# A change to a kernel

A Trainium2 kernel in Tile for eight cores. Each change is traced through the code before it is run; then its result is given, and at the end why.

## The kernel

This version passes the check below. Lines that stand in the diff are not repeated here, as marked.

~~~python
import numpy as np
import ml_dtypes
import concourse.bass as bass
from concourse import mybir
from concourse.kernels.custom_comms.mesh import tile_mesh_allgather_device, tile_mesh_alltoall_device
F32 = mybir.dt.float32
BF = mybir.dt.bfloat16
I32 = mybir.dt.int32
A = mybir.ActivationFunctionType
O = mybir.AluOpType
X = mybir.AxisListType.X
SH = ("core_a", "core_b", "hbm")
GROUPS = [list(range(8))]
# ... lines 14 to 20 stand in the diff
    row = (SH, None)
    vec = (SH,)
    return {
        "L0_attn_Wq": col, "L0_attn_Wk": col, "L0_attn_Wv": col, "L0_attn_Wa": col,
        "L0_attn_Wb": col, "L0_attn_Wg": col,
# ... lines 26 to 34 stand in the diff
    c = {}
    c["ident"] = (i == j) * 1.0
    def ref(b):
        return (i < 32 * b) * 1.0 + ((i // 32) == b) * 0.5
    for b in range(4):
        c["m%d" % b] = ((i <= j) * 1.0 - ref(b)) * (j < 32 * (b + 1))
    c["mD"] = (i < 32 * (j // 32)) * 1.0 + ((i // 32) == (j // 32)) * 0.5 - (i <= j) * 1.0
    c["mS"] = -((i <= j) * 1.0)
    last = ((i >= 96) * 1.0) + 0.0 * j
# ... lines 44 to 58 stand in the diff
    out = outs[0]
    x = ins["L0_attn_x"]
    cst_d = nc.inline_tensor(_consts(), name="cst")
    lt = np.zeros((128, 8, 8), np.float32)
    for e in range(8):
        lt[:, e, :e] = 1.0
    lt_d = nc.inline_tensor(lt.reshape(128, 64), name="ltm")
    vS = nc.dram_tensor("fb_v", [T, 256], BF)
    laS = nc.dram_tensor("fb_la", [T, 256], BF)
    bS_ = nc.dram_tensor("fb_b", [T, 2], F32)
    oS_ = nc.dram_tensor("fb_o", [T, 256], F32)
    from contextlib import ExitStack
    es = ExitStack()
    P1 = es.enter_context(tc.tile_pool(name="p1", bufs=1))
    PW = es.enter_context(tc.tile_pool(name="pw", bufs=2))
    PP = es.enter_context(tc.tile_pool(name="pp", bufs=1, space=bass.MemoryType.PSUM))
    def psA(shape, dt=F32, name="pa"):
        return PP.tile(shape, dt, name=name, tag="A", bufs=4)
# ... lines 77 to 85 stand in the diff
    xs = [fin_slot([128, 4, 256], BF, "xs") for _ in range(4)]
# ... lines 87 to 124 stand in the diff
    sy.dma_start(out=gwn[:], in_=ins["L0_ffn_gate_w"][:, :])
    gbb = P1.tile([128, 8], BF, name="gbb")
    sy.dma_start(out=gbb[:], in_=ins["L0_ffn_gate_bias"][:].unsqueeze(0).broadcast_to([128, 8]))
    ltm = P1.tile([128, 8, 8], F32, name="ltm")
    sy.dma_start(out=ltm[:], in_=lt_d[:, :].rearrange("p (a b) -> p a b", a=8))
    pid = sy.partition_id()
    xm = P1.tile([128, 2, 256], BF, name="xm")
# ... lines 132 to 143 stand in the diff
    def lnstats(st, mu, rs, lo, hi, n, eps, tag):
        w = hi - lo
        a = PW.tile([128, 16], F32, name="lna", tag="lna" + tag)
        b = PW.tile([128, 16], F32, name="lnb", tag="lnb" + tag)
        v.tensor_tensor(a[:, :w], st[:, lo:hi, 1], st[:, lo:hi, 4], O.subtract)
        v.tensor_tensor(mu[:, lo:hi], st[:, lo:hi, 1], st[:, lo:hi, 4], O.add)
        v.tensor_scalar(mu[:, lo:hi], mu[:, lo:hi], 0.5, None, O.mult)
        v.scalar_tensor_tensor(a[:, :w], a[:, :w], 0.25, a[:, :w], O.mult, O.mult)
        v.tensor_tensor(b[:, :w], st[:, lo:hi, 2], st[:, lo:hi, 5], O.add)
# ... lines 153 to 284 stand in the diff
    def run(n, src, which, readers):
# ... lines 286 to 307 stand in the diff
            if n:
                sh = PW.tile([128, 2, 128], BF, name="sh%d" % which, bufs=2)
                v.tensor_tensor(sh[:], state[which][:], Hd[n][:].rearrange("p (h d) -> p h d", h=2), O.mult)
            for h in range(2):
                te.matmul(px[:, h, :], Ks[n][:, h, :], iv[:, 3, h * 128:(h + 1) * 128], start=True, stop=(n == 0))
                if n:
                    te.matmul(px[:, h, :], ident, sh[:, h, :], start=False, stop=True)
            xb = PW.tile([128, 2, 128], BF, name="xb%d" % which, bufs=3)
# ... lines 316 to 359 stand in the diff
    def post(q, os_):
        stv = ost[:].rearrange("p n h s -> p (n h) s")
        muv = omu[:].rearrange("p n h -> p (n h)")
        rsv = ors[:].rearrange("p n h -> p (n h)")
        lnstats(stv, muv, rsv, 8 * q, 8 * q + 8, 128, LN_EPS * S2, "o")
        for n2 in range(2):
            pt = psB([128, 2, 2, 128], BF, name="pot")
            for j in range(2):
                n = 4 * q + 2 * n2 + j
                on = PW.tile([128, 2, 128], BF, name="on", bufs=3)
                for h in range(2):
                    v.tensor_scalar(on[:, h, :], os_[n][:, h, :], omu[:, n, h:h + 1], ors[:, n, h:h + 1], O.subtract, O.mult)
                    te.transpose(pt[:, j, h, :], on[:, h, :], ident)
# ... lines 373 to 436 stand in the diff
        sy.dma_start(out=vS[0:t1, :].rearrange("(n p) c -> p n c", p=128), in_=vt[:, 0:h1, :])
        sy.dma_start(out=laS[0:t1, :].rearrange("(n p) c -> p n c", p=128), in_=la[:, 0:h1, :])
        sy.dma_start(out=bS_[:, :].rearrange("(n p) c -> p n c", p=128), in_=bt[:])
        big = fin_slot([128, 512], F32, "fbig")
        idf = big[:, 0:128]
        Sf = big[:, 128:384]
        kc = big[:, 384:388]
# ... lines 444 to 450 stand in the diff
            ar, er = r1[:, 0:256], r1[:, 256:512]
            kr, wr = r2[:, 0:256], r2[:, 256:512]
            sy.dma_start(out=vl[:, 0, :], in_=vS[bass.ds(t, 1), :])
            sy.dma_start(out=vl[:, 1, :], in_=laS[bass.ds(t, 1), :])
            sy.dma_start(out=br[:], in_=bS_[bass.ds(t, 1), :])
            v.tensor_copy(kc[:, 0:2], kT[:, :, bass.ds(t, 1)].rearrange("p h o -> p (h o)"))
            v.tensor_copy(kc[:, 2:4], qT[:, :, bass.ds(t, 1)].rearrange("p h o -> p (h o)"))
            s.activation(ar, vl[:, 1, :], A.Exp, scale=-1.0)
            pa = psA([128, 512], name="fpa")
            po = psB([128, 512], name="fpo")
            for h in range(2):
                hs = slice(h * 128, (h + 1) * 128)
                te.matmul(pa[0:1, hs], kc[:, h:h + 1], Sf[:, hs], start=True, stop=True)
                te.matmul(pa[0:1, 256 + h * 128:384 + h * 128], kc[:, h:h + 1], idf, start=True, stop=True)
            v.tensor_tensor(er, vl[:, 0, :], pa[0:1, 0:256], O.subtract)
            v.tensor_copy(kr, pa[0:1, 256:512])
            for h in range(2):
                hs = slice(h * 128, (h + 1) * 128)
                v.tensor_scalar(wr[:, hs], er[:, hs], br[:, h:h + 1], None, O.mult)
            te.matmul(po[:, 0:256], onesf[0:1, :], ar, start=True, stop=True)
            for h in range(2):
                hs = slice(h * 128, (h + 1) * 128)
                te.matmul(po[:, 256 + h * 128:384 + h * 128], kr[:, hs], wr[:, hs], start=True, stop=True)
            v.tensor_tensor(Sf, Sf, po[:, 0:256], O.mult)
            v.tensor_tensor(Sf, Sf, po[:, 256:512], O.add)
            pq = psA([128, 512], name="fpq")
            for h in range(2):
                hs = slice(h * 128, (h + 1) * 128)
                te.matmul(pq[0:1, hs], kc[:, 2 + h:3 + h], Sf[:, hs], start=True, stop=True)
            orow = PW.tile([1, 256], F32, name="for", tag="iv", bufs=3)
            v.tensor_copy(orow[:], pq[0:1, 0:256])
            sy.dma_start(out=oS_[bass.ds(t, 1), :], in_=orow[:])
        for n in range(h0, h1):
            o32 = PW.tile([128, 2, 128], F32, name="fo32", tag="iv", bufs=3)
            sy.dma_start(out=o32[:], in_=oS_[n * 128:(n + 1) * 128, :].rearrange("p (h d) -> p h d", h=2))
            mv = PW.tile([128, 2, 6], F32, name="mv", bufs=1)
            fm = PW.tile([128, 2], F32, name="fm", bufs=1)
            fr = PW.tile([128, 2], F32, name="fr", bufs=1)
            for h in range(2):
                v.bn_stats(mv[:, h, :], o32[:, h, :])
            lnstats(mv, fm, fr, 0, 2, 128, LN_EPS * S2, "f")
            pt = psA([128, 2, 128], name="fpt")
# ... lines 493 to 505 stand in the diff
        m2 = PW.tile([128, 1], F32, name="m2")
        r2 = PW.tile([128, 1], F32, name="r2")
        v.bn_stats(st2[:, 0, :], x1[:])
        lnstats(st2, m2, r2, 0, 1, 256, LN_EPS, "y")
        xn2 = PW.tile([128, 256], BF, name="xn2", bufs=1)
        v.tensor_scalar(xn2[:], x1[:], m2[:, 0:1], r2[:, 0:1], O.subtract, O.mult)
        pt = psB([128, 2, 128], BF, name="px2")
        for k in range(2):
            te.transpose(pt[:, k, :], xn2[:, k * 128:(k + 1) * 128], ident)
        xT2 = PW.tile([128, 2, 128], BF, name="xT2", bufs=1)
        v.tensor_copy(xT2[:], pt[:])
        pr = psB([128, 8], name="prt")
# ... lines 518 to 524 stand in the diff
        c1 = PW.tile([128, 8, 8], F32, name="c1", bufs=1)
        c2 = PW.tile([128, 8, 8], F32, name="c2", bufs=1)
        sf = sb[:].unsqueeze(1).broadcast_to([128, 8, 8])
        se = sb[:].unsqueeze(2).broadcast_to([128, 8, 8])
        v.tensor_tensor(c1[:], sf, se, O.is_gt)
        v.tensor_tensor(c2[:], sf, se, O.is_equal)
        v.tensor_tensor(c2[:], c2[:], ltm[:], O.mult)
        v.tensor_tensor(c1[:], c1[:], c2[:], O.add)
        rk = PW.tile([128, 8], F32, name="rk")
        v.tensor_reduce(rk[:], c1[:], X, O.add)
        v.scalar_tensor_tensor(sc[:], rk[:], 1.5, sc[:], O.is_lt, O.mult)
        ws = PW.tile([128, 1], F32, name="ws")
        v.tensor_reduce(ws[:], sc[:], X, O.add)
        v.reciprocal(ws[:], ws[:])
        we = PW.tile([128, 8], BF, name="we")
        v.tensor_scalar(we[:], sc[:], ws[:, 0:1], None, O.mult)
        wb = fin_slot([128, 8, 128], BF, "web")
        for e4 in range(2):
            pw = psB([128, 4, 128], name="pwe")
            for e in range(4):
                te.matmul(pw[:, e, :], we[:, e4 * 4 + e:e4 * 4 + e + 1].broadcast_to([128, 128]), ident, start=True, stop=True)
            s.copy(wb[:, e4 * 4:e4 * 4 + 4, :], pw[:])
        xw = PW.tile([128, 8, 2, 128], BF, name="xw", tag="w5", bufs=3)
        for k in range(2):
            v.tensor_tensor(xw[:, :, k, :], xT2[:, k, :].unsqueeze(1).broadcast_to([128, 8, 128]), wb[:], O.mult)
        hT = PW.tile([88, 20, 128], BF, name="hT", tag="w5", bufs=3)
        for grp in [4, 0, 1, 2, 3]:
            pg = psB([88, 4, 128], name="pfg")
            pu = psB([88, 4, 128], name="pfu")
            for c in range(4):
                for k in range(2):
                    if grp == 4:
                        gc, uc, xu = 36 + c, 32 + c, xT2[:, k, :]
# ... lines 558 to 607 stand in the diff
~~~

## The check

Each version is built for the chip and then run in the instruction-level simulator with its race detector on. The run must end, and the outputs must be finite and agree with the reference within bounds. A version can fail by a data race, a semaphore race, a deadlock, NaN or inf, wrong values, a read of memory that it has not written, or a refusal by the build. The simulator fills memory that was never written with NaN and refuses most reads of bytes that still belong to an earlier tile. Tile gives a tile its slot at its first write; tiles of one tag take their slots in the order in which the code first writes them, while other ready work may be reordered; a deadlock over slots is found when the kernel is built. The race detector takes semaphore waits and drains, with what follows from them, as order. Queue order serves between TensorE's matmuls and transposes, except in the row-tile case below; on another engine it does not order a compute instruction's write after an earlier compute instruction's read, whatever the distance. It also counts as data races, when nothing orders them, two engines on one PSUM bank and 32-partition quadrant, reads included; two matmuls from different row tiles of one tiling mode into one bank and quadrant; and two Pool instructions in which different Q7 cores both read or both write the same 16 partitions, the cores being counted from each operand's start partition. A wait on an engine's compute instruction covers its earlier compute instructions. Most reads of SBUF or PSUM bytes last written under another tensor's name are refused, padding included.

## Change 1, to the kernel above

~~~diff
--- before.py
+++ after.py
@@ -14,7 +14,8 @@
 T, HID, D, NT = 2048, 256, 128, 16
 S2 = 2.0 ** -7
 LN_EPS = 1e-5
-RANGE_LIMIT = 152.0
+FIN_LIMIT = 2.0 ** 110
+GROW_LIMIT = 2.0 ** 57
 TOL2 = 2.0 ** -18
 def input_shard_spec():
     col = (None, SH)
@@ -26,9 +27,10 @@
         "L0_attn_ba": vec, "L0_attn_bb": vec,
         "L0_attn_qconv_w": row, "L0_attn_kconv_w": row, "L0_attn_vconv_w": row,
         "L0_attn_qconv_b": vec, "L0_attn_kconv_b": vec, "L0_attn_vconv_b": vec,
+        "L0_ffn_up_w": (SH, None, None), "L0_ffn_down_w": (SH, None, None),
+        "L0_ffn_shared_gw": row, "L0_ffn_shared_dw": ("hbm", ("core_a", "core_b")),
     }
-CONSTS = ["ident", "m0", "m1", "m2", "m3", "mD", "mS", "mSp", "mH", "mHp", "sh", "corner", "e0",
-          "maskk", "E0", "E1"]
+CONSTS = ["ident", "m0", "m1", "m2", "m3", "mD", "mS", "mSp", "mH", "mHp", "e0", "masks", "maskk"]
 def _consts():
     i = np.arange(128)[:, None]
     j = np.arange(128)[None, :]
@@ -44,15 +46,9 @@
     c["mSp"] = -0.5 * last
     c["mH"] = -(((i < 96) * 1.0) + 0.5 * (i >= 96)) + 0.0 * j
     c["mHp"] = -0.5 * last
-    c["sh"] = -((i == j - 1) * 1.0)
-    c["corner"] = -(((i == 127) & (j == 0)) * 1.0)
     c["e0"] = (i == 0) * 1.0 + 0.0 * j
+    c["masks"] = (i < j) * 1.0
     c["maskk"] = (i <= j) * 1.0
-    e = np.zeros((128, 256))
-    for p in range(128):
-        e[p, 60 + p // 32] = 1.0
-    c["E0"] = e[:, :128]
-    c["E1"] = e[:, 128:]
     return np.concatenate([c[k] for k in CONSTS], axis=1).astype(ml_dtypes.bfloat16)
 def kernel(tc, ins, outs):
     nc = tc.nc
@@ -77,9 +73,17 @@
     def psB(shape, dt=F32, name="pb"):
         return PP.tile(shape, dt, name=name, tag="B", bufs=4)
     v, s, g, te, sy = nc.vector, nc.scalar, nc.gpsimd, nc.tensor, nc.sync
-    def const(name):
+    last_tab = [None]
+    order = mybir.DependencyInfo(mybir.DependencyClass.NoSync, mybir.DependencyReason.SCHED_ONLY)
+    def act(*a, **k):
+        r = s.activation(*a, **k)
+        if last_tab[0] is not None:
+            tc.add_manual_dep(r.ins, last_tab[0], order, reason="table phase order")
+        last_tab[0] = r.ins.name
+        return r
+    def const(name, n=1):
         k = CONSTS.index(name)
-        return cst[:, k * 128:(k + 1) * 128]
+        return cst[:, k * 128:(k + n) * 128]
     NF = 8
     def fin_slot(shape, dt, name):
         return PW.tile(shape, dt, name=name, tag="fin", bufs=NF)
@@ -87,38 +91,43 @@
     xr = x[0].rearrange("(n p) c -> p n c", p=128)
     cst = P1.tile([128, len(CONSTS) * 128], BF, name="cst")
     sy.dma_start(out=xs[0][:], in_=xr[:, 0:4, :])
-    sy.dma_start(out=cst[:], in_=cst_d[:, :])
     def loadw(name):
-        t = P1.tile([128, 2, 256], BF, name=name) if name in ("Wa", "Wg") else fin_slot([128, 2, 256], BF, name)
+        t = P1.tile([128, 2, 256], BF, name=name)
         sy.dma_start(out=t[:], in_=ins["L0_attn_" + name][:, :].rearrange("(k p) n -> p k n", p=128))
         return t
-    cw = {}
-    for q in "kvq":
-        t = P1.tile([128, 2, 4], BF, name="cw" + q)
-        g.dma_start(out=t[:], in_=ins["L0_attn_%sconv_w" % q][:, :].rearrange("(h p) k -> p h k", p=128))
-        cw[q] = t
-    Wa = loadw("Wa")
-    Wk = loadw("Wk")
-    for i in range(1, 4):
-        sy.dma_start(out=xs[i][:], in_=xr[:, 4 * i:4 * i + 4, :])
-    Wv = loadw("Wv")
-    Wq = loadw("Wq")
-    Wg = loadw("Wg")
-    W = {"k": Wk, "v": Wv, "q": Wq}
-    Wb = P1.tile([128, 2, 2], BF, name="Wb")
-    g.dma_start(out=Wb[:], in_=ins["L0_attn_Wb"][:, :].rearrange("(k p) n -> p k n", p=128))
     rows = P1.tile([128, 3, 256], BF, name="rows")
     g.memset(rows[:], 0.0)
-    g.dma_start(out=rows[0:1, 0, :], in_=ins["L0_attn_ba"][:].unsqueeze(0))
-    g.dma_start(out=rows[0:1, 1, :], in_=ins["L0_attn_vconv_b"][:].unsqueeze(0))
-    g.dma_start(out=rows[0:1, 2, 0:2], in_=ins["L0_attn_bb"][:].unsqueeze(0))
+    Wa = loadw("Wa")
+    s.dma_start(out=cst[:, 0:128], in_=cst_d[:, 0:128])
+    s.dma_start(out=rows[0:1, 0, :], in_=ins["L0_attn_ba"][:].unsqueeze(0))
+    s.dma_start(out=cst[:, 128:], in_=cst_d[:, 128:])
+    cw16 = P1.tile([128, 3, 2, 4], BF, name="cw16")
+    for i, q in enumerate("kqv"):
+        s.dma_start(out=cw16[:, i], in_=ins["L0_attn_%sconv_w" % q][:, :].rearrange("(h p) k -> p h k", p=128))
+    W = {}
+    W["k"] = loadw("Wk")
+    W["q"] = loadw("Wq")
+    sy.dma_start(out=xs[1][:], in_=xr[:, 4:8, :])
+    W["v"] = loadw("Wv")
+    Wg = loadw("Wg")
+    for i in range(2, 4):
+        sy.dma_start(out=xs[i][:], in_=xr[:, 4 * i:4 * i + 4, :])
     cb16 = P1.tile([128, 6], BF, name="cb16")
-    g.dma_start(out=cb16[:, 0:2], in_=ins["L0_attn_kconv_b"][:].rearrange("(h p) -> p h", p=128))
-    g.dma_start(out=cb16[:, 2:4], in_=ins["L0_attn_qconv_b"][:].rearrange("(h p) -> p h", p=128))
+    s.dma_start(out=cb16[:, 0:2], in_=ins["L0_attn_kconv_b"][:].rearrange("(h p) -> p h", p=128))
+    s.dma_start(out=cb16[:, 2:4], in_=ins["L0_attn_qconv_b"][:].rearrange("(h p) -> p h", p=128))
+    s.dma_start(out=rows[0:1, 1, :], in_=ins["L0_attn_vconv_b"][:].unsqueeze(0))
+    s.dma_start(out=rows[0:1, 2, 0:2], in_=ins["L0_attn_bb"][:].unsqueeze(0))
+    Wb = P1.tile([128, 2, 2], BF, name="Wb")
+    s.dma_start(out=Wb[:], in_=ins["L0_attn_Wb"][:, :].rearrange("(k p) n -> p k n", p=128))
     g.dma_start(out=cb16[:, 4:5], in_=ins["L0_attn_ln_g"][:].unsqueeze(1))
     g.dma_start(out=cb16[:, 5:6], in_=ins["L0_attn_ln_b"][:].unsqueeze(1))
-    cb = P1.tile([128, 6], F32, name="cb")
-    g.tensor_copy(cb[:], cb16[:])
+    upn = PW.tile([88, 5, 256], BF, name="upn", tag="w5", bufs=3)
+    sy.dma_start(out=upn[:, 0:4, :], in_=ins["L0_ffn_up_w"][0].rearrange("(q p) c -> p q c", p=88))
+    sy.dma_start(out=upn[:, 4, :], in_=ins["L0_ffn_shared_gw"][:, :])
+    dnn = PW.tile([128, 5, 88], BF, name="dnn", tag="w5", bufs=3)
+    sy.dma_start(out=dnn[:, 0:4, :].rearrange("p (n q) h -> p n (q h)", n=2),
+                 in_=ins["L0_ffn_down_w"][0].rearrange("(n p) h -> p n h", p=128))
+    sy.dma_start(out=dnn[:, 4, :], in_=ins["L0_ffn_shared_dw"][:, :])
     Wo = P1.tile([128, 16, 256], BF, name="Wo")
     sy.dma_start(out=Wo[:], in_=ins["L0_attn_Wo"][:, :].rearrange("(k p) n -> p k n", p=128))
     gwn = P1.tile([8, 256], BF, name="gwn")
@@ -132,12 +141,11 @@
     for hf in range(2):
         sy.dma_start(out=xm[:, hf, :], in_=x[0][bass.ds(pid * 128 + hf * 1024, 128), :])
     ident = const("ident")
-    onesb = P1.tile([128, 128], BF, name="onesb")
-    g.memset(onesb[:], 1.0)
     epst = P1.tile([128, 2], F32, name="epst")
     g.memset(epst[:], -0.5)
-    xnT = P1.tile([128, 2, 3 + T], BF, name="xnT")
-    g.memset(xnT[:, :, 0:3], 0.0)
+    onesf = P1.tile([128, 128], F32, name="onesf")
+    g.memset(onesf[:], 1.0)
+    xnT = P1.tile([128, 2, T], BF, name="xnT")
     st = P1.tile([128, NT, 6], F32, name="st")
     mu = P1.tile([128, NT], F32, name="mu")
     rs = P1.tile([128, NT], F32, name="rs")
@@ -153,132 +161,137 @@
         v.scalar_tensor_tensor(b[:, :w], b[:, :w], 1.0 / n, a[:, :w], O.mult, O.add)
         v.tensor_scalar(b[:, :w], b[:, :w], eps, None, O.add)
         g.tensor_tensor(rs[:, lo:hi], b[:, :w], epst[:, 0:1].broadcast_to([128, w]), O.pow)
-    for q in range(4):
+    def ln1(q):
         for n in range(4 * q, 4 * q + 4):
             v.bn_stats(st[:, n, :], xs[q][:, n % 4, :])
         lnstats(st, mu, rs, 4 * q, 4 * q + 4, 256, LN_EPS, "x")
         pt = psA([128, 2, 512], BF, name="pxt")
         for n in range(4 * q, 4 * q + 4):
-            xn = PW.tile([128, 256], BF, name="xn", bufs=4)
+            xn = PW.tile([128, 256], BF, name="xn", bufs=3)
             v.tensor_scalar(xn[:], xs[q][:, n % 4, :], mu[:, n:n + 1], rs[:, n:n + 1], O.subtract, O.mult)
             for k in range(2):
                 te.transpose(pt[:, k, (n % 4) * 128:(n % 4 + 1) * 128], xn[:, k * 128:(k + 1) * 128], ident)
-        s.copy(xnT[:, :, 3 + 512 * q:3 + 512 * (q + 1)], pt[:])
+        s.copy(xnT[:, :, 512 * q:512 * (q + 1)], pt[:])
     def xT(k, t0, n):
-        return xnT[:, k, 3 + t0:3 + t0 + n]
-    Wc = {}
-    for q in "kvq":
-        cwf = PW.tile([128, 2, 4], F32, name="cwf", bufs=3)
-        g.tensor_copy(cwf[:], cw[q][:])
-        Wc[q] = P1.tile([128, 4, 2, 256], BF, name="Wc" + q)
-        wb = fin_slot([128, 4, 256], BF, "wbs")
-        for i in range(4):
-            pw = psB([128, 256], name="pwb")
-            for h in range(2):
-                dg = PW.tile([128, 128], BF, name="dg", bufs=3)
-                g.tensor_scalar(dg[:], ident, cwf[:, h, i:i + 1], None, O.mult)
-                te.matmul(pw[:, h * 128:(h + 1) * 128], onesb[:], dg[:], start=True, stop=True)
-            s.copy(wb[:, i, :], pw[:])
-        for i in range(4):
-            v.tensor_tensor(Wc[q][:, i, :, :], W[q][:], wb[:, i, :].unsqueeze(1).broadcast_to([128, 2, 256]), O.mult)
+        return xnT[:, k, t0:t0 + n]
     la = P1.tile([128, NT, 256], BF, name="la")
-    kT = P1.tile([128, 2, T + 1], BF, name="kT")
+    kT = P1.tile([128, 2, T], BF, name="kT")
     qT = P1.tile([128, 2, T], BF, name="qT")
     gT = P1.tile([128, 2, T], BF, name="gT")
     vt = P1.tile([128, NT, 256], BF, name="vt")
     bt = P1.tile([128, NT, 2], F32, name="bt")
-    ogT = P1.tile([128, NT, 2, 128], BF, name="ogT")
-    g.memset(kT[:, :, T:T + 1], 0.0)
-    e0 = const("e0")
-    onesf = P1.tile([128, 128], F32, name="onesf")
-    g.memset(onesf[:], 1.0)
-    pb_ = psB([128, NT, 2], name="pbeta")
-    for n in range(NT):
-        te.matmul(pb_[:, n, :], xT(0, n * 128, 128), Wb[:, 0, :], start=True, stop=False)
-        te.matmul(pb_[:, n, :], xT(1, n * 128, 128), Wb[:, 1, :], start=False, stop=False)
-        te.matmul(pb_[:, n, :], const("e0"), rows[:, 2, 0:2], start=False, stop=True)
-    s.activation(bt[:], pb_[:], A.Exp, scale=-1.0)
-    v.tensor_scalar(bt[:], bt[:], 1.0, None, O.add)
-    v.reciprocal(bt[:], bt[:])
-    v.tensor_scalar(bt[:], bt[:], S2, None, O.mult)
-    Fin, Fout, Hd = {}, {}, {}
-    def decay(n):
-        pz = psA([128, 256], name="pza")
-        te.matmul(pz[:], xT(0, n * 128, 128), Wa[:, 0, :], start=True, stop=False)
-        te.matmul(pz[:], xT(1, n * 128, 128), Wa[:, 1, :], start=False, stop=False)
-        te.matmul(pz[:], const("e0"), rows[:, 0, :], start=False, stop=True)
-        ez = PW.tile([128, 256], F32, name="ez")
-        s.activation(ez[:], pz[:], A.Exp, scale=-1.0)
-        g.tensor_scalar(ez[:], ez[:], 2.0 ** 63, None, O.min)
-        s.activation(la[:, n, :], ez[:], A.Ln, bias=1.0)
+    ogs = [P1.tile([128, 8, 256], BF, name="og0"), P1.tile([128, 8, 260], BF, name="og1")]
+    rn = P1.tile([128, 44], F32, name="rn")
+    def og(n):
+        return ogs[n // 8][:, n % 8, 0:256].rearrange("p (h t) -> p h t", h=2)
+    cwf = P1.tile([128, 3, 2, 4], F32, name="cwf")
+    cb = P1.tile([128, 6], F32, name="cb")
+    dg = P1.tile([128, 3, 2, 4, 128], BF, name="dg")
+    def diags():
+        v.tensor_copy(cwf[:], cw16[:])
+        for i in range(3):
+            for h in range(2):
+                for t in range(4):
+                    v.tensor_scalar(dg[:, i, h, t, :], ident, cwf[:, i, h, t:t + 1], None, O.mult)
+        g.tensor_copy(cb[:], cb16[:])
+    def decay(n2):
+        pz = psA([128, 2, 256], name="pza")
+        for j in range(2):
+            n = 2 * n2 + j
+            te.matmul(pz[:, j, :], xT(0, n * 128, 128), Wa[:, 0, :], start=True, stop=False)
+            te.matmul(pz[:, j, :], xT(1, n * 128, 128), Wa[:, 1, :], start=False, stop=False)
+            te.matmul(pz[:, j, :], const("e0"), rows[:, 0, :], start=False, stop=True)
+        act(la[:, 2 * n2:2 * n2 + 2, :], pz[:], A.Softplus, scale=-1.0)
+    Fin, Fy, Fo, Hd, Eg = {}, {}, {}, {}, {}
+    def beta(gq):
+        pb_ = psA([128, 4, 2], name="pbeta")
+        for n in range(4 * gq, 4 * gq + 4):
+            te.matmul(pb_[:, n % 4, :], xT(0, n * 128, 128), Wb[:, 0, :], start=True, stop=False)
+            te.matmul(pb_[:, n % 4, :], xT(1, n * 128, 128), Wb[:, 1, :], start=False, stop=False)
+            te.matmul(pb_[:, n % 4, :], const("e0"), rows[:, 2, 0:2], start=False, stop=True)
+        b = bt[:, 4 * gq:4 * gq + 4, :]
+        act(b, pb_[:], A.Exp, scale=-1.0)
+        v.tensor_scalar(b, b, 1.0, None, O.add)
+        v.reciprocal(b, b)
+        v.tensor_scalar(b, b, S2, None, O.mult)
+        e = fin_slot([128, 4, 256], BF, "eg")
+        act(e[:], la[:, 4 * gq:4 * gq + 4, :], A.Exp, accum_out=rn[:, 8 + gq:9 + gq])
+        Eg[gq] = e
     def factors(n):
         fi = fin_slot([128, 4, 256], BF, "fi")
-        fo = PW.tile([128, 2, 256], BF, name="fout", bufs=8)
-        hd = PW.tile([128, 256], BF, name="hd", bufs=8)
+        fo = PW.tile([128, 2, 256], BF, name="fout", bufs=5)
+        fy = PW.tile([128, 2, 256], BF, name="fy", bufs=5)
+        hd = PW.tile([128, 256], BF, name="hd", bufs=5)
         for b2 in range(2):
             p = psA([128, 2, 256], name="pf")
             for b in range(2):
                 te.matmul(p[:, b, :], const("m%d" % (2 * b2 + b)), la[:, n, :], start=True, stop=True)
-            s.activation(fi[:, 2 * b2:2 * b2 + 2, :], p[:], A.Exp)
+            act(fi[:, 2 * b2:2 * b2 + 2, :], p[:], A.Exp, accum_out=rn[:, 12 + 2 * n + b2:13 + 2 * n + b2])
         p = psA([128, 2, 256], name="pfo")
         te.matmul(p[:, 0, :], const("mD"), la[:, n, :], start=True, stop=True)
         te.matmul(p[:, 1, :], const("mS"), la[:, n, :], start=True, stop=(n == 0))
         if n:
             te.matmul(p[:, 1, :], const("mSp"), la[:, n - 1, :], start=False, stop=True)
-        s.activation(fo[:], p[:], A.Exp)
+        act(fo[:], p[:], A.Exp)
+        g.tensor_tensor(fy[:], fo[:], Eg[n // 4][:, n % 4, :].unsqueeze(1).broadcast_to([128, 2, 256]), O.mult)
         if n:
             p = psA([128, 256], name="pfh")
             te.matmul(p[:], const("mH"), la[:, n, :], start=True, stop=False)
             te.matmul(p[:], const("mHp"), la[:, n - 1, :], start=False, stop=True)
-            s.activation(hd[:], p[:], A.Exp)
-        Fin[n], Fout[n], Hd[n] = fi, fo, hd
+            act(hd[:], p[:], A.Exp)
+        Fin[n], Fo[n], Fy[n], Hd[n] = fi, fo, fy, hd
+    prev_raw = {}
     def proj(gq):
         t0 = gq * 512
-        for q, dst, b0 in (("k", kT, 0), ("q", qT, 2)):
-            for h in range(2):
-                pieces = [(t0, 512)]
-                if q == "k":
-                    pieces = [(0, 1)] if gq == 0 else []
-                    pieces.append((t0 + 1, 512 if gq < 3 else 511))
-                for ta, w in pieces:
-                    p = psA([128, 512], name="pqk")
-                    for i in range(4):
-                        for k in range(2):
-                            te.matmul(p[:, :w], Wc[q][:, i, k, h * 128:(h + 1) * 128], xT(k, ta - 3 + i, w),
-                                      start=(i == 0 and k == 0), stop=(i == 3 and k == 1))
-                    s.activation(dst[:, h, ta:ta + w], p[:, :w], A.Silu, bias=cb[:, b0 + h:b0 + h + 1])
+        raw = {}
+        for i, q in enumerate("kqv"):
+            r = PW.tile([128, 2, 515], BF, name="raw" + q, bufs=2)
+            if gq:
+                g.tensor_copy(r[:, :, 0:3], prev_raw[q][:, :, 512:515])
+            else:
+                g.memset(r[:, :, 0:3], 0.0)
+            for h in range(2):
+                p = psA([128, 512], name="praw")
+                for k in range(2):
+                    te.matmul(p[:], W[q][:, k, h * 128:(h + 1) * 128], xT(k, t0, 512), start=(k == 0), stop=(k == 1))
+                s.copy(r[:, h, 3:515], p[:])
+            raw[q] = prev_raw[q] = r
+        for i, (q, dst) in enumerate((("k", kT), ("q", qT))):
+            for h in range(2):
+                p = psA([128, 512], name="pqk")
+                for t in range(4):
+                    te.matmul(p[:], dg[:, i, h, t, :], raw[q][:, h, t:t + 512], start=(t == 0), stop=(t == 3))
+                act(dst[:, h, t0:t0 + 512], p[:], A.Silu, bias=cb[:, 2 * i + h:2 * i + h + 1])
         for n2 in range(2):
             p = psA([128, 2, 256], name="pv")
             for j in range(2):
-                n = gq * 4 + n2 * 2 + j
-                te.matmul(p[:, j, :], const("e0"), rows[:, 1, :], start=True, stop=False)
-                for i in range(4):
-                    for k in range(2):
-                        te.matmul(p[:, j, :], xT(k, n * 128 - 3 + i, 128), Wc["v"][:, i, k, :],
-                                  start=False, stop=(i == 3 and k == 1))
+                o0 = (2 * n2 + j) * 128
+                for h in range(2):
+                    te.matmul(p[:, j, h * 128:(h + 1) * 128], const("e0"), rows[:, 1, h * 128:(h + 1) * 128], start=True, stop=False)
+                    for t in range(4):
+                        te.matmul(p[:, j, h * 128:(h + 1) * 128], raw["v"][:, h, o0 + t:o0 + t + 128], dg[:, 2, h, t, :],
+                                  start=False, stop=(t == 3))
             n = gq * 4 + n2 * 2
-            s.activation(vt[:, n:n + 2, :], p[:], A.Silu)
+            act(vt[:, n:n + 2, :], p[:], A.Silu)
         for h in range(2):
             p = psA([128, 512], name="pg")
             for k in range(2):
                 te.matmul(p[:], Wg[:, k, h * 128:(h + 1) * 128], xT(k, t0, 512), start=(k == 0), stop=(k == 1))
-            s.activation(gT[:, h, t0:t0 + 512], p[:], A.Tanh, scale=0.5)
+            act(gT[:, h, t0:t0 + 512], p[:], A.Tanh, scale=0.5)
             g.tensor_scalar(gT[:, h, t0:t0 + 512], gT[:, h, t0:t0 + 512], 0.5, 0.5, O.mult, O.add)
     Gm, Ks = {}, {}
-    masks = const("maskk").unsqueeze(1).broadcast_to([128, 2, 128])
     def grams(n):
-        gm = PW.tile([128, 2, 256], BF, name="gm", bufs=8)
-        ks = PW.tile([128, 2, 128], BF, name="ks", bufs=8)
+        gm = PW.tile([128, 2, 256], BF, name="gm", bufs=5)
+        ks = PW.tile([128, 2, 128], BF, name="ks", bufs=5)
         p = psB([128, 2, 256], name="pgm")
         pk = psB([128, 2, 128], BF, name="pks")
         t0 = n * 128
         for h in range(2):
-            te.matmul(p[:, h, 0:128], kT[:, h, t0:t0 + 128], kT[:, h, t0 + 1:t0 + 129], start=True, stop=True)
+            te.matmul(p[:, h, 0:128], kT[:, h, t0:t0 + 128], kT[:, h, t0:t0 + 128], start=True, stop=True)
             te.matmul(p[:, h, 128:256], kT[:, h, t0:t0 + 128], qT[:, h, t0:t0 + 128], start=True, stop=True)
             te.transpose(pk[:, h, :], kT[:, h, t0:t0 + 128], ident)
         for h in range(2):
-            v.scalar_tensor_tensor(gm[:, h, :].rearrange("p (r t) -> p r t", r=2), p[:, h, :].rearrange("p (r t) -> p r t", r=2),
-                                   bt[:, n, h:h + 1], masks, O.mult, O.mult)
+            v.scalar_tensor_tensor(gm[:, h, :], p[:, h, :], bt[:, n, h:h + 1], const("masks", 2), O.mult, O.mult)
             s.activation(ks[:, h, :], pk[:, h, :], A.Copy, scale=bt[:, n, h:h + 1])
         Gm[n], Ks[n] = gm, ks
     state = {1: None, 2: None}
@@ -286,22 +299,25 @@
         iv = PW.tile([128, 4, 256], BF, name="iv%d" % which, tag="iv", bufs=3)
         v.tensor_tensor(iv[:], Fin[n][:], src.unsqueeze(1).broadcast_to([128, 4, 256]), O.mult)
         t0 = n * 128
-        res = []
-        for r in readers:
-            p = psB([128, 2, 256], name="pz%d" % r)
+        ps = [psB([128, 2, 256], name="pz%d" % r) for r in readers]
+        parts = 2 if n else 1
+        if n:
+            for r, p in zip(readers, ps):
+                rT = kT if r == 0 else qT
+                for h in range(2):
+                    for b in range(4):
+                        te.matmul(p[32 * b:32 * b + 32, 1, h * 128:(h + 1) * 128],
+                                  rT[:, h, t0 + 32 * b:t0 + 32 * b + 32], state[which][:, h, :], start=True, stop=True)
+        for r, p in zip(readers, ps):
             for h in range(2):
                 for b in range(4):
                     te.matmul(p[32 * b:32 * b + 32, 0, h * 128:(h + 1) * 128],
                               Gm[n][:, h, r * 128 + 32 * b:r * 128 + 32 * b + 32],
                               iv[:, b, h * 128:(h + 1) * 128], start=True, stop=True)
-            parts = 1
-            if n:
-                parts = 2
-                for h in range(2):
-                    lhs = kT[:, h, t0 + 1:t0 + 129] if r == 0 else qT[:, h, t0:t0 + 128]
-                    te.matmul(p[:, 1, h * 128:(h + 1) * 128], lhs, state[which][:, h, :], start=True, stop=True)
-            y = PW.tile([128, 2, 256], BF, name="y%d%d" % (which, r), bufs=(3 if which == 1 else 2))
-            v.tensor_tensor(y[:, :parts, :], p[:, :parts, :], Fout[n][:, :parts, :], O.mult)
+        res = []
+        for r, p in zip(readers, ps):
+            y = PW.tile([128, 2, 256], BF, name="y%d%d" % (which, r), bufs=2)
+            v.tensor_tensor(y[:, :parts, :], p[:, :parts, :], (Fy if r == 0 else Fo)[n][:, :parts, :], O.mult)
             res.append(y)
         if n < NT - 1:
             px = psB([128, 2, 128], name="px")
@@ -316,44 +332,41 @@
             s.copy(xb[:], px[:])
             state[which] = xb
         return res
-    Y1 = {}
+    Y1, Rd = {}, {}
     ost = P1.tile([128, NT, 2, 6], F32, name="ost")
     omu = P1.tile([128, NT, 2], F32, name="omu")
     ors = P1.tile([128, NT, 2], F32, name="ors")
-    ot = {}
     def pass1(n):
         (y,) = run(n, vt[:, n, :], 1, (0,))
-        Y1[n] = y
-        pu = psB([128, 256], name="pu")
-        te.matmul(pu[:], ident, vt[:, n, :], start=True, stop=False)
-        te.matmul(pu[:], const("sh"), y[:, 0, :], start=False, stop=(n == 0))
+        u = PW.tile([128, 256], BF, name="u1", bufs=3)
         if n:
-            te.matmul(pu[:], const("sh"), y[:, 1, :], start=False, stop=False)
-            te.matmul(pu[:], const("corner"), Y1[n - 1][:, 0, :], start=False, stop=(n == 1))
-            if n > 1:
-                te.matmul(pu[:], const("corner"), Y1[n - 1][:, 1, :], start=False, stop=True)
-        u = PW.tile([128, 256], BF, name="u1", bufs=3)
-        s.copy(u[:], pu[:])
+            ys = PW.tile([128, 256], BF, name="ys", bufs=3)
+            v.tensor_tensor(ys[:], y[:, 0, :], y[:, 1, :], O.add)
+            Y1[n] = ys[:]
+        else:
+            Y1[n] = y[:, 0, :]
+        v.tensor_tensor(u[:], vt[:, n, :], Y1[n], O.subtract)
         return u
-    rn = P1.tile([128, 3, NT], F32, name="rn")
     def pass2(n, u):
         y2, od = run(n, u[:], 2, (0, 1))
-        parts = 2 if n else 1
-        rd = PW.tile([128, 2, 256], BF, name="rd", tag="rd", bufs=2)
-        g.tensor_tensor(rd[:, :parts, :], y2[:, :parts, :], Y1[n][:, :parts, :], O.subtract)
+        if n % 4 == 0:
+            Rd[n // 4] = PW.tile([128, 4, 256], BF, name="rd", bufs=1)
+        rd = Rd[n // 4][:, n % 4, :]
+        g.tensor_tensor(rd, y2[:, 0, :], Y1[n], O.subtract)
         if n:
-            g.tensor_tensor(rd[:, 0, :], rd[:, 0, :], rd[:, 1, :], O.add)
+            g.tensor_tensor(rd, rd, y2[:, 1, :], O.add)
         o = PW.tile([128, 2, 128], BF, name="o", bufs=5)
+        of = o[:].rearrange("p h d -> p (h d)")
         if n:
-            v.tensor_tensor(o[:], od[:, 0, :].rearrange("p (h d) -> p h d", h=2),
-                            od[:, 1, :].rearrange("p (h d) -> p h d", h=2), O.add)
+            v.tensor_tensor(of, od[:, 0, :], od[:, 1, :], O.add)
         else:
-            v.tensor_copy(o[:], od[:, 0, :].rearrange("p (h d) -> p h d", h=2))
-        sq = PW.tile([128, 256], BF, name="sq", tag="sq", bufs=1)
-        s.activation(sq[:], rd[:, 0, :], A.Square, accum_out=rn[:, 0, n:n + 1])
-        sq2 = PW.tile([128, 256], BF, name="sq2", tag="sq", bufs=1)
-        s.activation(sq2[:], u[:], A.Square, accum_out=rn[:, 1, n:n + 1])
+            v.tensor_copy(of, od[:, 0, :])
         return o
+    def norms(q):
+        sq = PW.tile([128, 4, 256], BF, name="sq", tag="iv", bufs=3)
+        s.activation(sq[:], Rd[q][:], A.Square, accum_out=rn[:, q:q + 1])
+        sq2 = PW.tile([128, 4, 256], BF, name="sq2", tag="iv", bufs=3)
+        s.activation(sq2[:], vt[:, 4 * q:4 * q + 4, :], A.Square, accum_out=rn[:, 4 + q:5 + q])
     def ostats(n, o):
         for h in range(2):
             v.bn_stats(ost[:, n, h, :], o[:, h, :])
@@ -373,64 +386,62 @@
             n = 4 * q + 2 * n2
             ob = PW.tile([128, 2, 2, 128], BF, name="ob", bufs=2)
             s.activation(ob[:], pt[:], A.Identity, bias=cb[:, 5:6], scale=cb[:, 4:5])
-            v.tensor_tensor(ogT[:, n:n + 2, :, :], ob[:],
-                            gT[:, :, n * 128:(n + 2) * 128].rearrange("p h (n t) -> p n h t", n=2), O.mult)
-    upT = P1.tile([128, 2, 40, 88], BF, name="upT")
-    dnT = P1.tile([88, 20, 256], BF, name="dnT")
+            dst = ogs[n // 8][:, n % 8:n % 8 + 2, 0:256].rearrange("p n (h t) -> p n h t", h=2)
+            v.tensor_tensor(dst, ob[:], gT[:, :, n * 128:(n + 2) * 128].rearrange("p h (n t) -> p n h t", n=2), O.mult)
+    NU = 2 * 5 * 88
+    GW = P1.tile([128, 8, NU + 640], BF, name="GW")
     gwT = P1.tile([128, 2, 8], BF, name="gwT")
-    def prep_up(c0):
-        upn = PW.tile([88, 8, 256], BF, name="upn", tag="w5", bufs=3)
-        if c0 < 32:
-            for e in range(2):
-                sy.dma_start(out=upn[:, 4 * e:4 * e + 4, :],
-                             in_=ins["L0_ffn_up_w"][c0 // 4 + e].rearrange("(q p) c -> p q c", p=88))
-        else:
-            sy.dma_start(out=upn[:], in_=ins["L0_ffn_shared_gw"][:, :].rearrange("(q p) c -> p q c", p=88))
+    def prep_weights():
+        mw = PW.tile([128, NU + 640], BF, name="mw", tag="w5", bufs=3)
+        g.memset(mw[:, NU:], 0.0)
+        p = psB([128, 2, 5, 88], BF, name="put")
         for k in range(2):
-            p = psA([128, 8, 88], BF, name="put")
-            for c in range(8):
-                te.transpose(p[:, c, :], upn[:, c, k * 128:(k + 1) * 128], ident[0:88, 0:88])
-            nc.any.tensor_copy(upT[:, k, c0:c0 + 8, :], p[:])
-    def prep_dn(c0):
-        dnn = fin_slot([128, 2, 4, 88], BF, "dnn")
-        if c0 < 16:
-            for e in range(2):
-                sy.dma_start(out=dnn[:, :, 2 * e:2 * e + 2, :].rearrange("p n q h -> p n (q h)"),
-                             in_=ins["L0_ffn_down_w"][c0 // 2 + e].rearrange("(n p) h -> p n h", p=128))
-        else:
-            sy.dma_start(out=dnn[:].rearrange("p n q h -> p n (q h)"),
-                         in_=ins["L0_ffn_shared_dw"][:, :].rearrange("(n p) h -> p n h", p=128))
-        p = psA([88, 4, 256], BF, name="pdt")
+            for c in range(5):
+                te.transpose(p[:, k, c, :], upn[:, c, k * 128:(k + 1) * 128], ident[0:88, 0:88])
+        v.tensor_copy(mw[:, 0:NU].rearrange("p (k c m) -> p k c m", k=2, c=5), p[:])
+        p = psB([88, 5, 128], BF, name="pdt")
         for c in range(4):
-            for nh in range(2):
-                te.transpose(p[:, c, nh * 128:(nh + 1) * 128], dnn[:, nh, c, :], ident)
-        nc.any.tensor_copy(dnT[:, c0:c0 + 4, :], p[:])
-    def prep_gate():
-        p = psA([128, 2, 8], BF, name="pgt")
+            te.transpose(p[:, (c % 2) * 2 + c // 2, :], dnn[:, c, :], ident)
+        te.transpose(p[:, 4, :], dnn[:, 4, :], ident)
+        v.tensor_copy(mw[0:88, NU:].rearrange("p (c m) -> p c m", c=5), p[:])
+        tile_mesh_allgather_device(tc, GW[:], mw[:], "R p f -> S p R f", replica_groups=GROUPS)
+        p = psB([128, 2, 8], BF, name="pgt")
         for k in range(2):
             te.transpose(p[:, k, :], gwn[:, k * 128:(k + 1) * 128], ident[0:8, 0:8])
         v.tensor_copy(gwT[:], p[:])
-    def check_flag(h0, h1):
-        pb = psA([128, 256], name="pblk")
-        k0 = CONSTS.index("E0") * 128
-        for n in range(h0, h1):
-            te.matmul(pb[:], cst[:, k0 + 60 - 4 * (n - h0):k0 + 188 - 4 * (n - h0)], la[:, n, :],
-                      start=(n == h0), stop=(n == h1 - 1))
-        sm = PW.tile([128, 4], F32, name="stat", bufs=1)
-        mx = PW.tile([128, 1], F32, name="mx", bufs=1)
-        v.tensor_reduce(mx[:], pb[:], X, O.max)
-        v.tensor_scalar(sm[:, 2:3], mx[:], RANGE_LIMIT, None, O.is_gt)
-        v.tensor_reduce(sm[:, 0:2], rn[:, 0:2, h0:h1], X, O.add)
-        pf = psA([128, 4], name="pflag")
-        te.matmul(pf[:, 0:3], onesf[:], sm[:, 0:3], start=True, stop=True)
-        fl = PW.tile([128, 4], F32, name="fl", bufs=1)
-        v.tensor_copy(fl[:, 0:3], pf[:, 0:3])
-        v.tensor_scalar(fl[:, 1:2], fl[:, 1:2], TOL2, None, O.mult)
-        v.tensor_tensor(fl[:, 0:1], fl[:, 0:1], fl[:, 1:2], O.is_le)
-        v.tensor_scalar(fl[:, 2:3], fl[:, 2:3], 0.5, None, O.is_lt)
-        v.tensor_tensor(fl[:, 3:4], fl[:, 0:1], fl[:, 2:3], O.mult)
-        fi = P1.tile([128, 1], I32, name="fi%d" % h0)
-        v.tensor_copy(fi[:], fl[:, 3:4])
+    def up_chunk(k, c):
+        r, j = (c // 4, c % 4) if c < 32 else (c - 32, 4)
+        return GW[:, r, (k * 5 + j) * 88:(k * 5 + j + 1) * 88]
+    def dn_chunk(c):
+        if c < 16:
+            return GW[0:88, c // 2, NU + (c % 2) * 256:NU + (c % 2) * 256 + 256]
+        return GW[0:88, 2 * (c - 16):2 * (c - 16) + 2, NU + 512:NU + 640]
+    def put_flags():
+        f = PW.tile([128, 4], F32, name="flg", bufs=1)
+        m = PW.tile([128, 2], F32, name="fmx", bufs=1)
+        v.tensor_reduce(f[:, 0:2], rn[:, 0:8].rearrange("p (a q) -> p a q", a=2), X, O.add)
+        v.tensor_reduce(m[:, 0:1], rn[:, 8:12], X, O.max)
+        v.tensor_reduce(m[:, 1:2], rn[:, 12:44], X, O.max)
+        v.tensor_scalar(m[:, 0:1], m[:, 0:1], GROW_LIMIT, None, O.is_gt)
+        v.tensor_scalar(f[:, 3:4], m[:, 1:2], FIN_LIMIT, None, O.is_gt)
+        v.tensor_tensor(f[:, 2:3], m[:, 0:1], f[:, 3:4], O.add)
+        v.memset(f[:, 3:4], 0.0)
+        v.tensor_copy(ogs[1][:, :, 256:260], f[:].unsqueeze(1).broadcast_to([128, 8, 4]))
+    def get_flag(ogR):
+        f = PW.tile([128, 8, 4], F32, name="flr", bufs=1)
+        v.tensor_copy(f[:], ogR[:, :, 256:260])
+        pf = psA([128, 8, 4], name="pflag")
+        te.matmul(pf[:], onesf[:], f[:], start=True, stop=True)
+        fl = PW.tile([128, 8, 4], F32, name="fl", bufs=1)
+        v.tensor_copy(fl[:], pf[:])
+        v.tensor_scalar(fl[:, :, 1], fl[:, :, 1], TOL2, None, O.mult)
+        v.tensor_tensor(fl[:, :, 0], fl[:, :, 0], fl[:, :, 1], O.is_le)
+        v.tensor_scalar(fl[:, :, 2], fl[:, :, 2], 0.5, None, O.is_lt)
+        v.tensor_tensor(fl[:, :, 0], fl[:, :, 0], fl[:, :, 2], O.mult)
+        mn = PW.tile([128, 1], F32, name="fmn", bufs=1)
+        v.tensor_reduce(mn[:], fl[:, :, 0], X, O.min)
+        fi = P1.tile([128, 1], I32, name="flagi")
+        v.tensor_copy(fi[:], mn[:])
         return fi
     def fallback(h0, h1):
         t1 = h1 * 128
@@ -444,7 +455,7 @@
         v.tensor_copy(idf, ident)
         v.memset(Sf, 0.0)
         with tc.For_i(0, t1, 1) as t:
-            vl = PW.tile([1, 2, 256], BF, name="fvl", tag="rd", bufs=2)
+            vl = PW.tile([1, 2, 256], BF, name="fvl", tag="rd", bufs=1)
             r1 = PW.tile([1, 512], F32, name="fr1", tag="iv", bufs=3)
             r2 = PW.tile([1, 512], F32, name="fr2", tag="iv", bufs=3)
             br = PW.tile([1, 2], F32, name="fbr", bufs=1)
@@ -493,13 +504,13 @@
             for h in range(2):
                 v.tensor_scalar(o32[:, h, :], o32[:, h, :], fm[:, h:h + 1], fr[:, h:h + 1], O.subtract, O.mult)
                 te.transpose(pt[:, h, :], o32[:, h, :], idf)
-            ob = PW.tile([128, 2, 128], BF, name="fob", tag="rd", bufs=2)
+            ob = PW.tile([128, 2, 128], BF, name="fob", tag="ob", bufs=2)
             s.activation(ob[:], pt[:], A.Identity, bias=cb[:, 5:6], scale=cb[:, 4:5])
-            v.tensor_tensor(ogT[:, n, :, :], ob[:], gT[:, :, n * 128:(n + 1) * 128], O.mult)
-    def ffn(hf, ogR):
+            v.tensor_tensor(og(n), ob[:], gT[:, :, n * 128:(n + 1) * 128], O.mult)
+    def ffn(hf, ogR, act=s.activation):
         pa = psB([128, 256], name="pwo")
         for k in range(16):
-            te.matmul(pa[:], ogR[:, k // 2, k % 2, :], Wo[:, k, :], start=(k == 0), stop=(k == 15))
+            te.matmul(pa[:], ogR[:, k // 2, (k % 2) * 128:(k % 2 + 1) * 128], Wo[:, k, :], start=(k == 0), stop=(k == 15))
         x1 = PW.tile([128, 256], F32, name="x1", bufs=1)
         v.tensor_tensor(x1[:], pa[:], xm[:, hf, :], O.add)
         st2 = PW.tile([128, 1, 6], F32, name="st2")
@@ -518,7 +529,7 @@
         for k in range(2):
             te.matmul(pr[:], xT2[:, k, :], gwT[:, k, :], start=(k == 0), stop=(k == 1))
         sc = PW.tile([128, 8], F32, name="sc")
-        s.activation(sc[:], pr[:], A.Tanh, scale=0.5)
+        act(sc[:], pr[:], A.Tanh, scale=0.5)
         v.tensor_scalar(sc[:], sc[:], 0.5, 0.5, O.mult, O.add)
         sb = PW.tile([128, 8], F32, name="sb")
         v.tensor_tensor(sb[:], sc[:], gbb[:], O.add)
@@ -558,50 +569,68 @@
                     else:
                         e, sidx = 2 * grp + c // 2, c % 2
                         gc, uc, xu = 4 * e + sidx, 4 * e + 2 + sidx, xw[:, e, k, :]
-                    te.matmul(pg[:, c, :], upT[:, k, gc, :], xT2[:, k, :], start=(k == 0), stop=(k == 1))
-                    te.matmul(pu[:, c, :], upT[:, k, uc, :], xu, start=(k == 0), stop=(k == 1))
+                    te.matmul(pg[:, c, :], up_chunk(k, gc), xT2[:, k, :], start=(k == 0), stop=(k == 1))
+                    te.matmul(pu[:, c, :], up_chunk(k, uc), xu, start=(k == 0), stop=(k == 1))
             sg = PW.tile([88, 4, 128], BF, name="sg", bufs=2)
-            s.activation(sg[:], pg[:], A.Silu)
+            act(sg[:], pg[:], A.Silu)
             v.tensor_tensor(hT[:, 4 * grp:4 * grp + 4, :], sg[:], pu[:], O.mult)
         pd = psB([128, 256], name="pdn")
         for c in [16, 17, 18, 19] + list(range(16)):
-            te.matmul(pd[:], hT[:, c, :], dnT[:, c, :], start=(c == 16), stop=(c == 15))
+            te.matmul(pd[:], hT[:, c, :], dn_chunk(c), start=(c == 16), stop=(c == 15))
         y = PW.tile([128, 256], BF, name="yout", bufs=1)
         v.tensor_tensor(y[:], pd[:], x1[:], O.add)
         return y
+    def exchange(hf):
+        w = 260 if hf else 256
+        ogR = PW.tile([128, 8, w], BF, name="ogR%d" % hf, tag="w5", bufs=3)
+        tile_mesh_alltoall_device(tc, ogR[:], ogs[hf][:], replica_groups=GROUPS)
+        return ogR
+    def finish(hf, y):
+        ya = PW.tile([128, 8, 256], BF, name="ya", tag="w5", bufs=3)
+        tile_mesh_allgather_device(tc, ya[:], y[:], "R p f -> S p R f", replica_groups=GROUPS)
+        sy.dma_start(out=out[0, hf * 1024:(hf + 1) * 1024, :].rearrange("(r p) c -> p r c", p=128), in_=ya[:])
+    ln1(0)
+    decay(0)
+    decay(1)
+    diags()
+    proj(0)
+    for q in range(1, 4):
+        ln1(q)
+    beta(0)
+    for n in range(4):
+        factors(n)
+    for n2 in range(2, 8):
+        decay(n2)
+    ogR = None
     for gq in range(4):
-        hf = gq // 2
         tiles = range(4 * gq, 4 * gq + 4)
-        for n in tiles:
-            decay(n)
-        proj(gq)
-        for n in tiles:
-            factors(n)
         os_ = {}
         for n in tiles:
             grams(n)
             u = pass1(n)
             os_[n] = pass2(n, u)
             ostats(n, os_[n])
+        if gq == 3:
+            norms(gq)
+            put_flags()
         post(gq, os_)
         if gq == 0:
-            for c0 in range(0, 40, 8):
-                prep_up(c0)
-            for c0 in range(0, 20, 4):
-                prep_dn(c0)
-            prep_gate()
-        if gq % 2 == 0:
-            continue
-        lo, hi = hf * 8, hf * 8 + 8
-        fi = check_flag(lo, hi)
-        flag = nc.values_load(fi[0:1, 0:1], min_val=0, max_val=1)
-        with tc.If(flag < 1):
-            fallback(lo, hi)
-        ogR = PW.tile([128, 8, 2, 128], BF, name="ogR", tag="w5", bufs=3)
-        tile_mesh_alltoall_device(tc, ogR[:].rearrange("p r h t -> p r (h t)"),
-                                  ogT[:, lo:hi, :, :].rearrange("p r h t -> p r (h t)"), replica_groups=GROUPS)
-        y = ffn(hf, ogR)
-        ya = PW.tile([128, 8, 256], BF, name="ya", tag="w5", bufs=3)
-        tile_mesh_allgather_device(tc, ya[:], y[:], "R p f -> S p R f", replica_groups=GROUPS)
-        sy.dma_start(out=out[0, hf * 1024:(hf + 1) * 1024, :].rearrange("(r p) c -> p r c", p=128), in_=ya[:])
+            prep_weights()
+        if gq % 2:
+            ogR = exchange(gq // 2)
+        if gq < 3:
+            norms(gq)
+            proj(gq + 1)
+            beta(gq + 1)
+            for n in range(4 * gq + 4, 4 * gq + 8):
+                factors(n)
+        if gq == 2:
+            finish(0, ffn(0, ogR, act))
+    fi = get_flag(ogR)
+    flag = nc.values_load(fi[0:1, 0:1], min_val=0, max_val=1)
+    finish(1, ffn(1, ogR, act))
+    with tc.If(flag < 1):
+        fallback(0, NT)
+        for hf in range(2):
+            finish(hf, ffn(hf, exchange(hf)))
     es.close()
~~~

### Trace

1. The diff in order.
- Constants: `CONSTS` drops to 13 names; `masks` and `maskk` are adjacent; `const(name, n)`.
- `act` chains table activations with NoSync edges.
- Loads: Wk/Wq/Wv move to P1; small loads move to the ACT queue; sharded `upn`, `dnn` take tag w5.
- `ln1`, `diags`, two-tile `decay`, `beta` (eg in tag fin), `factors` (new `fy`), `proj` (raw tiles, diagonal conv), `grams` (strict mask).
- `run`: column-tiled state matmuls come first; `pass1`, `pass2`, `norms`.
- `ogs` replaces `ogT`; og1 has 260 columns. `prep_weights` gathers `GW`. `put_flags`/`get_flag` ride on the exchange.
- Fallback runs once, at the end, with its own collectives.

2. Constants. Are all lookups still present? `sh`, `corner`, `E0`, `E1` lost their users with the old `pu` and `check_flag`. `masks` is index 11 and `maskk` 12, so `const("masks", 2)` is columns 1408..1663 of 1664, and both DMAs together cover 0..1663.

3. Weight layout. `up_w[0]` is [352, 256]; q goes to upn[:, q], shared_gw to slot 4. Transposes put (k, c) at `(k*5+c)*88`, and `up_chunk` reads `(k*5+j)*88` from rank c//4 or c-32. For down, dnn index is 2n+q; it goes to `(c%2)*2+c//2` = 2q+n, so q*256 holds n=0,1 contiguously, as `dn_chunk` reads. The shared down shard: in SH hbm varies fastest, so rank r holds n=r%2 and chunk r//2; `GW[0:88, 2*(c-16):2*(c-16)+2, ...]` takes n=0,1 of that chunk. Correct. The moving operand is [88,2,128] against pd [128,256]: equal 256 elements, legal as an access pattern.

4. Is mw fully written? Columns 0:880 come from a 128-partition copy; 880:1520 get `g.memset` and then rows 0:88. PSUM sizes are 1760 B and 1280 B, each within one bank. Nothing unwritten is gathered.

5. Tag w5, 3 slots, outside the If: upn, dnn, mw, ogR0, xw, hT, ya, ogR1, xw, hT, ya. ogR0 waits for upn (read in prep_weights); xw and hT wait for dnn and mw, whose readers precede them; ya waits for ogR0, last read by the Wo matmuls. ogR1 comes after those; its last readers, get_flag and Wo, precede the second ya. No cycle.

6. Tag fin, 8 slots: xs0-3, eg0, fi0-2, then fi3 reuses xs0, eg1 xs1, fi4, fi5 xs2, xs3; fi6 takes a slot whose readers (eg0 in factors(3), or fi0 in run) are already coded. At ffn(0) eg3 and fi12-15 can be live, plus web: six. Closed.

7. Other tags. fout, fy, hd, gm, ks have 5 buffers; four tiles are used before the next four are made. `rd` has one: `norms(gq)` precedes the next `pass2` at n%4==0. raw has two per letter: proj(2) takes proj(0)'s slot, whose last reader was the 3-column copy in proj(1). For n=0 Y1 is a view of y10; its reader pass2(0) precedes pass1(1). `Hd[0]` is neither written nor read.

8. Does the `act` chain close a cycle? Each edge points to an earlier call in code order, on one engine; slot waits run the same way. ffn(0) acts precede the gq=3 loop and need only ogR0, requested at gq=1. No cycle.

9. The `run` mathematics. The fallback reads S before decay at t, so y_t needs exp(cum_s - cum_{t-1}). Fo gives exp(-cum_t), and `fy = fo * exp(la)` restores it. The strict mask i<j is s<t. `kT[:, h, t0:...]` replaces the shifted key, hence no kT pad. u = v - y aligns without `sh`. Both halves of fy are used when n>0. Consistent.

10. PSUM in `run`. The state matmuls write p[32b:32b+32, 1, ...] with start and stop; the Gm matmuls then write column 0. Is a cleared bit harmful? The Trainium skill's PSUM page states that `first_mm` clears bits, not data, over the bank and quadrants. Every group of the state and Gm matmuls is a single matmul, so data stands. K=128 throughout, so only column tiles differ. Two pz tiles and px use three of four B slots.

11. Conv. raw column t+i is token t0+t-3+i; diagonals select cwf[i,h,t]; columns 0:3 are zero for gq=0 and 512:515 of the previous raw otherwise. Bias index 2*i+h matches cb16 0:2 and 2:4. Order k, q, v agrees in cw16, dg and raw.

12. Call order. proj(0) needs ln1(0), diags. beta(gq) reads la of decay(2gq), decay(2gq+1): for gq=0 before, for the rest in the 2..7 loop after all ln1. factors(n) reads la n-1.

13. Flags. rn columns 0:8, 8:12, 12:44 are all written by norms, beta, factors before `put_flags`; norms(3) precedes it. og1 256:260 is written before exchange(1). Each core sums all eight blocks, so the branch is the same everywhere and collectives inside the If are entered by all or none. Fallback writes all 16 tiles through `og(n)`, then both halves again.

14. DMA casts. The Trainium skill's DMA page limits casts to GpSimd queues. Could the small loads, moved to ACT, be casts? gate_bias already loads into BF on sync, and x and Wo do too, which points to bf16 inputs; dtype lines are not printed.

15. Space, 32 B padded. P1: 110592 (GW 24320, la/kT/qT/gT/vt 40960, og 8256, xnT 8192, Wo 8192, dg 6144, W 5120, cst 3328, rows 1536, xm 1024, ost 768, onesf 512, gwn 512, the rest 1728). PW: fin 16384, w5 15360, fout/fy/hd 12800, raw 12480, gm/ks 7680, iv 6144, y 6144, ffn 5632, xb 3072, u1/ys 3072, o 2560, sh 2048, rd 2048, ob 2048, xn 1536, on 1536, ln 1024, flags and fallback 512: 102080. Total 212672 of about 208 KiB (224 KiB less 16 KiB, by the SBUF page). It fits with little to spare; the earlier version sums to 211520. A further hidden reservation could break it.

16. Softplus replaces Exp then Ln: la = softplus(-z), same value. The skill's function list is open-ended and does not settle its table; `SCHED_ONLY` is likewise not shown.

17. Weighing. No race, slot cycle or unwritten read was found; layouts and algebra agree. The riskiest new access is the hbm-split shared down chunk, closed by `GW[0:88, 2*(c-16):2*(c-16)+2, ...]`. The remaining doubt is a refusal by the build over the small slack, Softplus, or collectives under If. The forecast is a pass.

Verdict before the run: it passes the check (chance of passing: 70 in 100).

### Result

The version passed the check.

## Why change 1 passed

A near version produced NaN or inf:

~~~text
concourse.bass_interp.WorkerFailure: Worker process crashed during simulation: 1 (exit code 1), 2 (exit code 1), 5 (exit code 1), 7 (exit code 1)
Worker 1 raised bass_rust.NonfiniteError: flg_3240 has 8 nan elements, 0.09765625%
(The other workers' errors are in this exception's `raised`, and on stderr.)
~~~

From that version to this one:

~~~diff
--- before.py
+++ after.py
@@ -181,5 +181,5 @@
     vt = P1.tile([128, NT, 256], BF, name="vt")
     bt = P1.tile([128, NT, 2], F32, name="bt")
-    ogs = [P1.tile([128, 8, 256], BF, name="og0"), P1.tile([128, 8, 264], BF, name="og1")]
+    ogs = [P1.tile([128, 8, 256], BF, name="og0"), P1.tile([128, 8, 260], BF, name="og1")]
     rn = P1.tile([128, 44], F32, name="rn")
     def og(n):
@@ -426,8 +426,9 @@
         v.tensor_scalar(f[:, 3:4], m[:, 1:2], FIN_LIMIT, None, O.is_gt)
         v.tensor_tensor(f[:, 2:3], m[:, 0:1], f[:, 3:4], O.add)
-        v.tensor_copy(ogs[1][:, :, 256:264], f[:].bitcast(BF).unsqueeze(1).broadcast_to([128, 8, 8]))
+        v.memset(f[:, 3:4], 0.0)
+        v.tensor_copy(ogs[1][:, :, 256:260], f[:].unsqueeze(1).broadcast_to([128, 8, 4]))
     def get_flag(ogR):
         f = PW.tile([128, 8, 4], F32, name="flr", bufs=1)
-        v.tensor_copy(f[:].rearrange("p r c -> p (r c)").bitcast(BF).rearrange("p (r c) -> p r c", r=8), ogR[:, :, 256:264])
+        v.tensor_copy(f[:], ogR[:, :, 256:260])
         pf = psA([128, 8, 4], name="pflag")
         te.matmul(pf[:], onesf[:], f[:], start=True, stop=True)
@@ -581,5 +582,5 @@
         return y
     def exchange(hf):
-        w = 264 if hf else 256
+        w = 260 if hf else 256
         ogR = PW.tile([128, 8, w], BF, name="ogR%d" % hf, tag="w5", bufs=3)
         tile_mesh_alltoall_device(tc, ogR[:], ogs[hf][:], replica_groups=GROUPS)
~~~

The change could most easily break where fp32 check sums cross the all-to-all in a bf16 tile. `v.tensor_copy(ogs[1][:, :, 256:260], f[:].unsqueeze(1).broadcast_to([128, 8, 4]))` reads `f` as fp32 and converts each sum, so a finite sum in range stays finite. `v.tensor_copy(f[:], ogR[:, :, 256:260])` widens it again before `get_flag` compares. Rounding to bf16 slightly shifts the ratio tested against `TOL2`.

The near version shipped raw bytes with `f[:].bitcast(BF)`. The low half of an fp32 is arbitrary mantissa bits, and read as bf16 it is NaN whenever its eight exponent bits are all ones and its fraction is nonzero. The message fits: 8 elements at 0.09765625% make 8192, which is 128 × 8 × 8, the broadcast bitcast read of `flg`. Eight is one half-word in one partition, seen through eight copies. Likely it is a low half of column 0 or 1, since columns 2 and 3 hold small whole numbers there. Only workers 1, 2, 5 and 7 are listed as crashed, which fits dependence on data.

The rule comes from the message: a NaN that a `tensor_copy` reads under its operand's dtype fails the run, even where only bytes are meant to move. The widths 264 and 260 follow the packing. Whether the chip's copy would keep such bytes was not run.

The trace in hindsight. The forecast was right. Step 13 came closest: it checked that all 44 `rn` columns are written and that every core sees the same flags. It did not examine the dtype crossing from `f` to `ogs[1]`, the place where the near version failed, so the pass was reached without closing that risk. Two steps claim slightly too much, without effect on the forecast. Step 8's "need only ogR0" leaves out `gwT` and `GW`, which the router and the Silu inputs also read; both are requested earlier, at gq=0. Step 16's "same value" leaves out the old clamp of `ez` at `2.0 ** 63`, so it holds only below that clamp. The numbers hold: the mask columns 1408..1663, the PSUM sizes 1760 and 1280 B, and the totals 212672 and 211520 B all recount.

Step 3's "In SH hbm varies fastest" rested on an unprinted rank order, and step 14's bf16 inputs on unprinted dtypes. The result settles these, and the doubts over the small slack, Softplus, `SCHED_ONLY` and building collectives under the If. It does not show that the fallback arm ran.

To carry over. When fp32 statistics ride in a bf16 tile through a collective, check whether each copy converts the value or bitcasts it: the low half of an ordinary fp32 number can be a bf16 NaN that the simulator rejects.
